# A change to a kernel

A Trainium2 kernel in raw Bass. Each change is traced through the code before it is run; then its result is given, and at the end why.

## The inputs

From the reference program:

~~~python
kernel_name = 'mk_macaron_d1_jaxref_r4_d1dc18'
~~~

The reference program's inputs, by name, type and shape:

~~~text
L0_attn_x: float32 [16, 512, 256]
L0_attn_Wq: float32 [256, 256]
L0_attn_bq: float32 [256]
L0_attn_Wk: float32 [256, 256]
L0_attn_bk: float32 [256]
L0_attn_Wv: float32 [256, 256]
L0_attn_bv: float32 [256]
L0_attn_Wo: float32 [256, 256]
L0_attn_bo: float32 [256]
L0_ffn_sim_matrix: float32 [256, 16]
L0_ffn_gates: float32 [16]
L0_ffn_q_proj: float32 [16, 256, 64]
L0_ffn_k_proj: float32 [16, 256, 64]
L0_ffn_v_proj: float32 [16, 256, 64]
L0_ffn_o_proj: float32 [16, 64, 256]
~~~

## The kernel

This version passes the check below. Parts that the changes do not touch are left out, as marked.

~~~python
from contextlib import ExitStack
import concourse.bass as bass
from concourse import mybir
F32 = mybir.dt.float32
ALU = mybir.AluOpType
ACT = mybir.ActivationFunctionType
ds = bass.ds
P = 128
NB, T, D = 16, 512, 256
KC = D // P
TPB = T // P
TILES = NB * TPB
H, HD = 16, D // 16
HG = 4
GROUPS = H // HG
STEPS = NB * GROUPS
UNITS = HG * TPB
E, ED = 16, 64
QKV = 3 * ED
TOPK = 31
ROUNDS = (TOPK + 7) // 8
LAST = TOPK - 8 * (ROUNDS - 1) - 1
SLOTS = 16
RING = 8
TOP_LAG, EXP_LAG, MASK_LAG, OUT_LAG, PV_LAG, CTX_LAG = 3, 4, 5, 6, 7, 8
RINGE = 4
LAG_B = 5
LAG_A = 5
RINGX = 10
CHUNKS = E // 2
CTXW = HG * (HD + 1)
BIG = 3.0e38
MASKED = -1.0e30
START = {"a": 3, "b": 0}
BANK = {
    "ctxT": (-1, 2), "x": (0, 1), "hT": (2, 2), "lg": (3, 1),
    "ch0": (8, 1), "ch1": (8, 2), "ch2": (9, 1), "ch3": (9, 2), "ch4": (10, 1), "ch5": (10, 2), "ch6": (11, 1),
    "ch7": (11, 2), "qkT": (13, 1), "sc": (13, 2), "pT": (16, 2), "pv": (17, 1), "mixT0": (18, 1),
    "mixT1": (18, 2), "y": (19, 1), "xn": (21, 2),
}
ONLY_A, ONLY_B = ("ctxT", "x"), ("xn",)
def fill(job, key, t, last=False):
    keys = [k for k in BANK if k not in (ONLY_B if job == "a" else ONLY_A)]
    def time(k):
        return 2 * BANK[k][0] + BANK[k][1]
    own = keys.index(key)
    after = 0 if last else sum(time(k) + 2 * SLOTS < time(key) for k in keys)
    still = 0 if isinstance(t, int) and t == 0 else sum(time(k) - 2 * SLOTS > time(key) for k in keys)
    return t * len(keys) + (own + after - still)
def fills(job):
    return TILES * (len(BANK) - len(ONLY_B if job == "a" else ONLY_A))
def build(nc, x, wqk, bqk, wv, bv, wo, bo, sim, gates, wf, wof, out):
    with ExitStack() as ctx:
        def sb(name, *shape):
            return ctx.enter_context(nc.sbuf_tensor(name, list(shape), F32))
        def bank(name):
            return ctx.enter_context(nc.psum_tensor(name, [P, 512], F32))
        def sem(name):
            return ctx.enter_context(nc.semaphore(name))
        ident = sb("ident", P, P)
        ident2 = sb("ident2", P, P)
        ones = sb("ones", P, P)
        minus_half = sb("minus_half", P, E)
        minus_one = sb("minus_one", P, E)
        simg = sb("simg", P, E)
        maskw = sb("maskw", P, (2 * TPB - 1) * P)
        wo_sb = sb("wo_sb", P, KC, D)
        bo_row = sb("bo_row", 1, D)
        wf_sb = sb("wf_sb", P, KC, E * QKV)
        wof_sb = sb("wof_sb", P, E * ED // P, D)
        simn = sb("simn", P, KC, E)
        simsq = sb("simsq", P, KC, E)
        simr = sb("simr", P, E)
        gate_row = sb("gate_row", 1, 4, E)
        sig = sb("sig", P, E)
        wqk_cur = sb("wqk_cur", P, 2 * KC, P)
        bqk_cur = sb("bqk_cur", P, 2)
# ... lines 78 to 81 left out
        QT = sb("QT", P, T)
        KT = sb("KT", P, T)
        VT = sb("VT", HG * HD, T)
        V1 = sb("V1", P, TPB, HG, 2 * HD)
        cT = sb("cT", P, P)
        S = sb("S", P, RING, T)
        W = sb("W", P, 2, T)
        M8 = sb("M8", P, RING, 8 * ROUNDS)
        NM = sb("NM", P, RING, 1)
        MK = sb("MK", P, T)
        EX = sb("EX", P, RINGE, T)
# ... lines 93 to 98 left out
        class Job:
            def __init__(self, n):
# ... lines 101 to 145 left out
                self.mixT = sb(f"mixT_{n}", P, E * ED // P, P)
        jobs = {n: Job(n) for n in "ab"}
        for n, J in jobs.items():
            J.F = bank(f"pF{n}")
            J.sem = {k: sem(f"{k}_{n}") for k in (
                "full", "read",
                "x_in", "x_sum", "x_mean", "x_sq", "x_eps", "x_rstd", "x_bias", "h_norm", "h_sq", "h_guard",
                "h_rinv", "lg", "lg_top", "lg_pair", "lg_repl", "gate", "gate_exp", "gate_em", "gate_sum",
                "gate_rec", "rw", "qkv_add", "qk_ready", "v_ready", "sc_max", "sc_nmax", "sc_exp",
                "sc_rec", "rw_sum", "mix")}
        jobs["a"].sem.update({k: sem(k) for k in ("ctx_rec", "ctx_norm", "out_st")})
        jobs["b"].sem.update({k: sem(k) for k in ("y_mean", "y_sq", "y_eps", "y_rstd", "y_bias", "xn_norm")})
        y = sb("y", P, D)
        smy = sb("smy", P, 1)
# ... lines 160 to 163 left out
        vex = sb("vex", P, 1)
        xn = sb("xn", P, D)
        pS = [bank("pS0"), bank("pS1")]
        pT = [bank("pT0"), bank("pT1")]
        pO = bank("pO")
        pG = bank("pG")
# ... lines 170 to 199 left out
        PASSES = 2 * ROUNDS - 1
        TH = 8 * (ROUNDS - 1) + LAST
        block = ctx.enter_context(nc.Block())
        def wait(eng, s, v):
            if not isinstance(v, int) or v > 0:
                eng.wait_ge(s, v)
        def held(eng, *counts):
            for s, v in counts:
                wait(eng, s, v)
            eng.sem_inc(s_passed[eng.engine], 1)
# ... lines 210 to 230 left out
        def both(a, b, j):
            out = []
            for n, (t, before) in (("a", a), ("b", b)):
                if before is not None:
                    out.append((jobs[n], before, j - START[n] + SLOTS, t is None))
                if t is not None:
                    out.append((jobs[n], t, j - START[n], False))
            return out
        def masked(eng, s, l):
            if l < 0:
                s, l = s - 1, l + UNITS
            if isinstance(s, int) and s < 0:
                return
            if l % HG == HG - 1:
                wait(eng, s_prd, s * TPB + (l // HG + 1))
            else:
                wait(eng, s_pr, s * (UNITS - TPB) + (l // HG * (HG - 1) + l % HG + 1))
        def lagged(s, j, lag, attn, prev):
            if (j >= lag and not attn) or (j < lag and not prev):
                return None
            return s * UNITS + (j - lag)
        x_t = x.rearrange("b (n p) d -> (b n) p d", p=P)
        out_t = out.rearrange("b (n p) d -> (b n) p d", p=P)
        LOADS = 6
        @block.sync
        def _(sp):
            sp.dma_start(simn[:], sim.rearrange("(c p) e -> p c e", p=P)).then_inc(s_ld, 16)
            sp.dma_start(gate_row[:, 0, :], gates).then_inc(s_ld, 16)
            sp.dma_start(jobs["b"].x[:, 0:D], x_t[0]).then_inc(jobs["b"].sem["x_in"], 16)
            sp.dma_start(wf_sb[:], wf).then_inc(s_ld, 16)
            sp.dma_start(wof_sb[:], wof).then_inc(s_ld, 16)
            sp.dma_start(wo_sb[:], wo).then_inc(s_ld, 16)
            sp.dma_start(bo_row[:], bo).then_inc(s_ld, 16)
            def step(sp, s, attn, prev, a, b, nx):
                if nx is not None:
# ... lines 266 to 277 left out
                    last = isinstance(s, int) and s >= STEPS - LAG_B or (
                        s is not None and not isinstance(s, int) and s.min_val >= STEPS - LAG_B)
                    sp.wait_ge(jobs["b"].sem["read"],
                               fills("b") if last else fill("b", "xn", nb * TPB + TPB - 1) + 1)
                    sp.dma_start(xnT[:], xnT_all[:, ds((nb % 2) * KC * T, KC * T)]
                                 .rearrange("p (c t) -> p c t", c=KC)).then_inc(s_xc, 16)
                t, before = b
                if t is not None:
                    J = jobs["b"]
                    if before is not None:
                        sp.wait_ge(J.sem["full"], fill("b", "y", before) + 1)
                    sp.dma_start(J.x[:, ds((t + 1) % 2 * D, D)], x_t[ds((t + 1) % TILES, 1)]
                                 .rearrange("a p d -> (a p) d")).then_inc(J.sem["x_in"], 16)
                t, before = a
                if before is not None:
                    J = jobs["a"]
                    sp.wait_ge(J.sem["read"], fill("a", "y", before, t is None) + 1)
                    sp.dma_start(out_t[ds(before, 1)].rearrange("a p d -> (a p) d"), y[:]
                                 ).then_inc(J.sem["out_st"], 16)
            emit(sp, step)
            sp.wait_ge(jobs["a"].sem["out_st"], 16 * TILES)
            sp.wait_ge(jobs["b"].sem["x_in"], 16 * (TILES + 1))
        @block.tensor
        def _(pe):
            pe.wait_ge(s_ld, 16 * LOADS)
            pe.wait_ge(s_cst, 3)
            pe.wait_ge(s_simsq, 1)
            for c in range(KC):
                mm = nc.tensor.matmul(pG[:, 0:E], ones[:], simsq[:, c, :], start=c == 0, stop=c == KC - 1)
            mm.then_inc(s_simps, 1)
            pe.wait_ge(s_grec, 1)
            nc.tensor.matmul(pO[:, 0:E], ones[0:1, :], gate_row[:, 3, :], start=True, stop=True).then_inc(s_gps, 1)
            pe.wait_ge(s_simr, 1)
            pe.wait_ge(s_sig, 1)
            pe.wait_ge(s_simn, 1)
            pe.wait_ge(s_ini, 4)
            def x_add(F, two, src, t, ring):
                return nc.tensor.matmul(F[:, 0:D], (ident2 if two else ident)[:], src[:, ds((t % ring) * D, D)],
                                        start=False, stop=True)
            def ffn(J, t, r, part, last):
                q = J.sem
                F = J.F
                key = [k for k in BANK if BANK[k] == (r, part) and k not in (ONLY_B if J.n == "a" else ONLY_A)]
                if not key:
                    return
                key = key[0]
                ready = {"ctxT": ("ctx_norm", t + 1), "hT": ("h_norm", t + 1), "qkT": ("qk_ready", t + 1),
                         "pT": ("sc_exp", t + 1), "pv": ("v_ready", t + 1), "mixT0": ("mix", t + 1),
                         "xn": ("xn_norm", t + 1), "x": ("read", None), "y": ("read", None)}.get(key)
                waits = []
                if ready and ready[1] is not None:
                    waits.append((q[ready[0]], ready[1]))
                if key == "x":
                    waits.append((jobs["b"].sem["read"], fill("b", "y", t) + 1))
                waits.append((q["read"], fill(J.n, key, t, last)))
                if key == "qkT":
                    held(pe, *waits)
                else:
                    for w in waits:
                        wait(pe, *w)
                if key == "ctxT":
                    cn = ctxn[:].rearrange("p g h d -> p (g h d)")
                    for c in range(KC):
                        mm = nc.tensor.transpose(F[:, c * P:(c + 1) * P], cn[:, c * P:(c + 1) * P], ident[:])
                if key == "x":
                    for c in range(KC):
                        nc.tensor.matmul(F[:, 0:D], ctxT[:, c, :], wo_sb[:, c, :], start=c == 0, stop=False)
                    nc.tensor.matmul(F[:, 0:D], ones[0:1, :], bo_row[:], start=False, stop=False)
                    mm = x_add(F, False, x1r, t, RINGX)
                if key == "hT":
                    for c in range(KC):
                        mm = nc.tensor.transpose(F[:, c * P:(c + 1) * P], J.h[:, c * P:(c + 1) * P], ident[:])
                if key == "lg":
                    for c in range(KC):
                        mm = nc.tensor.matmul(F[:, 0:E], J.hT[:, c, :], simn[:, c, :], start=c == 0,
                                              stop=c == KC - 1)
                if key[:2] == "ch":
                    w = 2 * QKV
                    at = int(key[2:]) * w
                    for c in range(KC):
                        mm = nc.tensor.matmul(F[:, 0:w], J.hT[:, c, :], wf_sb[:, c, at:at + w],
                                              start=c == 0, stop=c == KC - 1)
                if key == "qkT":
                    for c in range(2):
                        mm = nc.tensor.transpose(F[0:ED, c * P:(c + 1) * P], J.qk[:, c * ED:(c + 1) * ED], ident[:])
                if key == "sc":
                    nc.tensor.matmul(F[:, :], J.qT[0:ED, :], J.kT[0:ED, :], start=True, stop=False)
                    mm = nc.tensor.matmul(F[:, :], ident[:], maskw[:, ds((TPB - 1 - t % TPB) * P, T)],
                                          start=False, stop=True)
                if key == "pT":
                    for c in range(TPB):
                        mm = nc.tensor.transpose(F[:, c * P:(c + 1) * P], J.Pf[:, c * P:(c + 1) * P], ident[:])
                if key == "pv":
                    for c in range(TPB):
                        mm = nc.tensor.matmul(F[:, 0:ED], J.PTf[:, c * P:(c + 1) * P], J.vall[:, c, :],
# ... lines 373 to 378 left out
                if key == "y":
                    for c in range(E * ED // P):
                        nc.tensor.matmul(F[:, 0:D], J.mixT[:, c, :], wof_sb[:, c, :], start=c == 0, stop=False)
                    mm = x_add(F, True, J.x, t, 2)
                if key == "xn":
                    for c in range(KC):
                        mm = nc.tensor.transpose(F[:, c * P:(c + 1) * P], xn[:, c * P:(c + 1) * P], ident[:])
                mm.then_inc(q["full"], 1)
            def step(pe, s, attn, prev, a, b, nx):
                for j in range(SLOTS):
# ... lines 389 to 405 left out
                    if u is not None:
# ... lines 407 to 409 left out
                        for c in range(TPB):
                            mm = nc.tensor.transpose(pT[lj % 2][:, c * P:(c + 1) * P],
                                                     EX[:, lj % RINGE, c * P:(c + 1) * P], ident[:])
                        mm.then_inc(s_pt, 1)
# ... lines 414 to 443 left out
                        pe.wait_ge(s_w, 64 * (nx + 1))
                        pe.wait_ge(s_xc, 16 * (nx + 1))
                        if attn:
                            pe.wait_ge(s_ve, s + 1)
                        for c in range(KC):
                            mm = nc.tensor.matmul(pG[:, :], wqk_cur[:, c, :], xnT[:, c, :], start=c == 0,
                                                  stop=c == KC - 1)
                        mm.then_inc(s_qp, 1)
                    if nx is not None and j == 15:
                        pe.wait_ge(s_qe, nx + 1)
                        for c in range(KC):
                            mm = nc.tensor.matmul(pG[:, :], wqk_cur[:, KC + c, :], xnT[:, c, :], start=c == 0,
                                                  stop=c == KC - 1)
                        mm.then_inc(s_kp, 1)
            emit(pe, step)
        @block.scalar
        def _(act):
            act.wait_ge(s_ld, 16 * LOADS)
            nc.scalar.activation(gate_row[:, 1, :], gate_row[:, 0, :], ACT.Exp, scale=-1.0).then_inc(s_gexp, 1)
            act.wait_ge(s_gps, 1)
            nc.scalar.copy(sig[:], pO[:, 0:E]).then_inc(s_sig, 1)
            def ffn(J, t, r, part, last):
                q = J.sem
                F = J.F
                x_now = J.x[:, ds((t % 2) * D, D)]
                if J.n == "b" and (r, part) == (0, 1):
                    held(act, (q["x_in"], (t + 1) * 16))
                    nc.scalar.activation(J.junk[:], x_now, ACT.Copy, accum_out=J.sm[:]).then_inc(q["x_sum"], 1)
                if (r, part) == (1, 1):
                    held(act, (q["x_mean"], t + 1))
                    nc.scalar.activation(J.junk[:], x_now, ACT.Square, bias=J.mn[:], accum_out=J.vs[:]
                                         ).then_inc(q["x_sq"], 1)
                if (r, part) == (2, 1):
                    held(act, (q["x_bias"], t + 1))
                    nc.scalar.activation(J.h[:], x_now, ACT.Identity, scale=J.rstd[:], bias=J.nmr[:]
                                         ).then_inc(q["h_norm"], 1)
                    act.wait_ge(q["h_norm"], t + 1)
                    nc.scalar.activation(J.junk[:], J.h[:], ACT.Square, accum_out=J.ss[:]).then_inc(q["h_sq"], 1)
                if (r, part) == (6, 1):
                    act.wait_ge(q["gate"], 7 * t + 7)
                    nc.scalar.activation(J.eg[:], J.RL[:], ACT.Exp, bias=J.nv[:]).then_inc(q["gate_exp"], 1)
                if (r, part) == (7, 1):
                    act.wait_ge(q["gate_em"], t + 1)
                    nc.scalar.activation(J.junk[:, 0:E], J.em[:], ACT.Copy, accum_out=J.gs[:]
                                         ).then_inc(q["gate_sum"], 1)
                if (r, part) == (16, 1):
                    act.wait_ge(q["sc_nmax"], t + 1)
                    nc.scalar.activation(J.Pf[:], J.Sr[:], ACT.Exp, bias=J.nm[:], scale=ED ** -0.5,
                                         accum_out=J.rs[:]).then_inc(q["sc_exp"], 1)
                if J.n == "b" and (r, part) == (20, 1):
                    held(act, (q["y_mean"], t + 1))
                    nc.scalar.activation(J.junk[:], x1r[:, ds((t % RINGX) * D, D)], ACT.Square, bias=mny[:],
                                         accum_out=vsy[:]).then_inc(q["y_sq"], 1)
                if J.n == "b" and (r, part) == (21, 1):
                    held(act, (q["y_bias"], t + 1))
                    nc.scalar.activation(xn[:], x1r[:, ds((t % RINGX) * D, D)], ACT.Identity, scale=rstdx[:],
                                         bias=nmrx[:]).then_inc(q["xn_norm"], 1)
                key = [k for k in BANK if BANK[k] == (r, part) and k not in (ONLY_B if J.n == "a" else ONLY_A)]
                if not key:
                    return
                key = key[0]
                waits = [(q["full"], fill(J.n, key, t, last) + 1)]
                if key == "lg":
                    waits.append((q["h_rinv"], t + 1))
                if key == "ch0":
                    waits.append((q["rw"], t + 1))
                if key == "y" and J.n == "a":
                    waits.append((q["out_st"], t * 16))
                if key == "xn" and (not isinstance(t, int) and t.min_val >= LAG_B or isinstance(t, int) and
                                    t >= LAG_B):
                    waits.append((s_xc, (t - LAG_B + 1) * 16))
                held(act, *waits) if key in ("x", "y", "xn") else [wait(act, *w) for w in waits]
                two = F[:, 0:D].rearrange("p (c t) -> p c t", c=KC)
                if key == "ctxT":
                    ins = nc.scalar.copy(ctxT[:], two)
                if key == "x":
                    ins = nc.scalar.activation(x_now, F[:, 0:D], ACT.Copy, accum_out=J.sm[:])
                if key == "hT":
                    ins = nc.scalar.copy(J.hT[:], two)
                if key == "lg":
                    ins = nc.scalar.activation(J.Lr[:], F[:, 0:E], ACT.Copy, scale=J.rinv[:])
                if key[:2] == "ch":
                    for k in range(2):
                        e = 2 * int(key[2:]) + k
                        ins = nc.scalar.activation(J.MX[:, e, :], F[:, k * QKV:(k + 1) * QKV], ACT.Copy,
                                                   scale=J.rw[:, e:e + 1])
                if key == "qkT":
                    nc.scalar.copy(J.qT[0:ED, :], F[0:ED, 0:P])
                    ins = nc.scalar.copy(J.kT[0:ED, ds((t % TPB) * P, P)], F[0:ED, P:2 * P])
                if key == "sc":
                    ins = nc.scalar.copy(J.Sr[:], F[:])
                if key == "pT":
                    ins = nc.scalar.copy(J.PTf[:], F[:])
                if key == "pv":
                    ins = nc.scalar.copy(J.att[:], F[:, 0:ED])
                if key[:4] == "mixT":
                    k = 4 * int(key[4:])
                    ins = nc.scalar.copy(J.mixT[:, k:k + 4, :], F[:].rearrange("p (c t) -> p c t", c=4))
                if key == "y":
                    if J.n == "a":
                        ins = nc.scalar.activation(y[:], F[:, 0:D], ACT.Copy, scale=0.5)
                    else:
                        ins = nc.scalar.activation(x1r[:, ds((t % RINGX) * D, D)], F[:, 0:D], ACT.Copy,
                                                   scale=0.5, accum_out=smy[:])
                if key == "xn":
                    off = ((t // TPB) % 2) * (KC * T) + (t % TPB) * P
                    for c in range(KC):
                        ins = nc.scalar.copy(xnT_all[:, ds(off + c * T, P)], F[:, c * P:(c + 1) * P])
                ins.then_inc(q["read"], 1)
            def step(act, s, attn, prev, a, b, nx):
                for j in range(SLOTS):
# ... lines 555 to 566 left out
                    if lagged(s, j, CTX_LAG, attn, prev) is not None and (j - CTX_LAG) % HG == HG - 1:
                        lq = (j - CTX_LAG) % SLOTS // HG
                        ls = s if j >= CTX_LAG else s - 1
                        if not isinstance(ls, int) and ls.min_val >= LAG_A or isinstance(ls, int) and ls >= LAG_A:
                            act.wait_ge(jobs["a"].sem["ctx_norm"], ls - LAG_A + 1)
                        act.wait_ge(s_ot, ls * TPB + lq + 1)
                        nc.scalar.copy(ctxr[:, ds((ls // GROUPS) % 2, 1), ds(ls % GROUPS, 1),
# ... lines 574 to 579 left out
                    if u is not None:
                        lj = (j - OUT_LAG) % SLOTS
                        act.wait_ge(s_pt, u + 1)
                        wait(act, s_pv, u - 1)
                        nc.scalar.copy(PTs[:, lj % 2, :], pT[lj % 2][:]).then_inc(s_pe, 1)
                    for J, t, r, last in both(a, b, j):
                        ffn(J, t, r, 2, last)
# ... lines 587 to 606 left out
                        nc.scalar.activation(KT[:], pG[:], ACT.Identity, bias=bqk_cur[:, 1:2]).then_inc(s_ke, 1)
            emit(act, step)
        @block.vector
        def _(dve):
            nc.vector.memset(V1[:], 0.0).then_inc(s_ini, 1)
            dve.wait_ge(s_ini, 1)
            nc.vector.memset(V1[:, :, :, HD:HD + 1], 1.0)
            for n in "ab":
                J = jobs[n]
                nc.vector.memset(J.mr8[:], BIG)
                nc.vector.memset(J.kT[:], 0.0)
                ins = nc.vector.memset(J.vall[:], 0.0)
                ins.then_inc(s_ini, 1)
            dve.wait_ge(s_ld, 16 * LOADS)
            nc.vector.tensor_tensor(simsq[:], simn[:], simn[:], ALU.mult).then_inc(s_simsq, 1)
            dve.wait_ge(s_gexp, 1)
            nc.vector.tensor_scalar(gate_row[:, 2, :], gate_row[:, 1, :], 1.0, None, ALU.add).then_inc(s_gadd, 1)
            dve.wait_ge(s_gadd, 1)
            nc.vector.reciprocal(gate_row[:, 3, :], gate_row[:, 2, :]).then_inc(s_grec, 1)
            dve.wait_ge(s_simps, 1)
            nc.vector.tensor_scalar(simg[:], pG[:, 0:E], 1e-24, None, ALU.max).then_inc(s_simg, 1)
            dve.wait_ge(s_simr, 1)
            for c in range(KC):
                ins = nc.vector.tensor_tensor(simn[:, c, :], simn[:, c, :], simr[:], ALU.mult)
            ins.then_inc(s_simn, 1)
            dve.wait_ge(s_ini, 3)
            nc.vector.memset(M8[:], 0.0).then_inc(s_ini, 1)
            dve.wait_ge(s_ini, 4)
            dve.wait_ge(s_cst, 3)
            nc.vector.memset(M8[:], 0.0).then_inc(s_const, 1)
            dve.wait_ge(s_sig, 1)
            def ffn(J, t, r, last):
                q = J.sem
                if J.n == "a" and r == -3:
                    held(dve, (s_o, (t // TPB) * (GROUPS * TPB) + GROUPS * TPB))
                    nc.vector.reciprocal(crec[:], ctxr[:, ds((t // TPB) % 2, 1), :, ds((t % TPB) * CTXW, CTXW)]
                                         .rearrange("p a g (h e) -> p (a g) h e", h=HG)[:, :, :, HD]
                                         ).then_inc(q["ctx_rec"], 1)
                if r == 4:
                    wait(dve, q["read"], fill(J.n, "lg", t) + 1)
                    nc.vector.tensor_tensor(J.L[:], J.Lr[:], sig[:], ALU.subtract).then_inc(q["lg"], 1)
                    held(dve, (q["lg"], t + 1))
                    nc.vector.max(J.v8[:], J.L[:]).then_inc(q["lg_top"], 1)
                    dve.wait_ge(q["lg_top"], t + 1)
                    nc.vector.tensor_copy(J.mr8[:, 0:2], J.v8[:, 0:2]).then_inc(q["lg_pair"], 1)
                    held(dve, (q["lg_pair"], t + 1))
                    nc.vector.match_replace(J.R[:], J.mr8[:], J.L[:], -BIG).then_inc(q["lg_repl"], 1)
                if r == 14:
                    held(dve, (q["read"], fill(J.n, "sc", t) + 1))
                    nc.vector.reduce_max(J.mxr[:], J.Sr[:], axis=mybir.AxisListType.X).then_inc(q["sc_max"], 1)
            def keep(s, j, attn, prev):
                v = lagged(s, j, MASK_LAG + 1, attn, prev)
                l = (j - MASK_LAG - 1) % SLOTS
                if v is None or l % HG != HG - 1:
                    return
                dve.wait_ge(s_ex, v + 1)
                nc.vector.scalar_tensor_tensor(
                    out=EX[:, l % RINGE, :], in0=S[:, l % RING, :], scalar=M8[:, l % RING, TH:TH + 1],
                    in1=EX[:, l % RINGE, :], op0=ALU.is_ge, op1=ALU.mult).then_inc(s_prd, 1)
            def step(dve, s, attn, prev, a, b, nx):
                for j in range(SLOTS):
                    u = lagged(s, j, TOP_LAG, attn, prev)
                    if j % 2 == 1:
                        if u is None and prev and j < MASK_LAG + 1:
                            dve.wait_ge(s_tk, s * UNITS * PASSES)
                        keep(s, j, attn, prev)
                    if u is not None and j % 2 == 1:
                        done = u * PASSES
                        r0 = (j - TOP_LAG) % RING
                        src = [S[:, r0 + i, :] for i in range(2)]
                        for k in range(PASSES):
                            if k == 2:
                                dve.wait_ge(s_tk, done + 2)
                                nc.vector.tensor_scalar(NM[:, r0:r0 + 2, 0], M8[:, r0:r0 + 2, 0], -HD ** -0.5, None,
                                                        ALU.mult).then_inc(s_nm, 1)
                            for i in range(2):
                                m = M8[:, r0 + i, k // 2 * 8:k // 2 * 8 + 8]
                                if k == 0:
                                    held(dve, (s_ev, u + i + 1))
                                else:
                                    held(dve, (s_tk, done + 2 * k + i - 1))
                                if k % 2 == 0:
                                    nc.vector.max(m, src[i]).then_inc(s_tk, 1)
                                else:
                                    to = W[:, i, :]
                                    nc.vector.match_replace(to, m, src[i], -BIG).then_inc(s_tk, 1)
# ... lines 693 to 697 left out
        def _(pool):
            nc.gpsimd.memset(ident[:], 0.0).then_inc(s_cst, 1)
            nc.gpsimd.memset(ones[:], 1.0)
            nc.gpsimd.memset(minus_half[:], -0.5)
            nc.gpsimd.memset(minus_one[:], -1.0)
            nc.gpsimd.memset(maskw[:], 0.0).then_inc(s_cst, 1)
            pool.wait_ge(s_cst, 2)
            nc.gpsimd.affine_select(out=maskw[:], in_=maskw[:], compare_op=ALU.is_ge, fill=MASKED,
                                    base=(TPB - 1) * P, pattern=[[-1, (2 * TPB - 1) * P]], channel_multiplier=1)
            nc.gpsimd.affine_select(out=ident2[:], in_=ident[:], compare_op=ALU.not_equal, fill=2.0, base=0,
                                    pattern=[[-1, P]], channel_multiplier=1)
            nc.gpsimd.affine_select(out=ident[:], in_=ident[:], compare_op=ALU.not_equal, fill=1.0, base=0,
                                    pattern=[[-1, P]], channel_multiplier=1).then_inc(s_cst, 1)
            pool.wait_ge(s_cst, 3)
            pool.wait_ge(s_simg, 1)
            nc.gpsimd.tensor_tensor(simr[:], simg[:], minus_half[:], ALU.pow).then_inc(s_simr, 1)
            def rstd(src, v1, v2, op1, op2, guarded, out, src_ready, guard_ready, out_ready, t):
                held(pool, (src_ready, t + 1))
                ops = (op1,) if op2 is None else (op1, op2)
                nc.gpsimd.tensor_scalar(guarded[:], src[:], v1, v2, *ops).then_inc(guard_ready, 1)
                pool.wait_ge(guard_ready, t + 1)
                nc.gpsimd.tensor_tensor(out[:], guarded[:], minus_half[:, 0:1], ALU.pow).then_inc(out_ready, 1)
            def ffn(J, t, r, last):
                q = J.sem
                if J.n == "a" and r == -2:
                    held(pool, (q["ctx_rec"], t + 1))
                    c = ctxr[:, ds((t // TPB) % 2, 1), :, ds((t % TPB) * CTXW, CTXW)].rearrange(
                        "p a g (h e) -> p (a g) h e", h=HG)
                    nc.gpsimd.tensor_tensor(ctxn[:], c[:, :, :, 0:HD],
                                            crec[:].unsqueeze(3).broadcast_to([P, GROUPS, HG, HD]),
                                            ALU.mult).then_inc(q["ctx_norm"], 1)
                if r == 0:
                    held(pool, (q["x_sum"], t + 1) if J.n == "b" else (q["read"], fill("a", "x", t) + 1))
                    nc.gpsimd.tensor_scalar(J.mn[:], J.sm[:], -1.0 / D, None, ALU.mult).then_inc(q["x_mean"], 1)
                if r == 1:
                    rstd(J.vs, 1.0 / D, 1e-5, ALU.mult, ALU.add, J.ve, J.rstd, q["x_sq"], q["x_eps"],
                         q["x_rstd"], t)
                    held(pool, (q["x_rstd"], t + 1))
                    nc.gpsimd.tensor_scalar(J.nmr[:], J.mn[:], J.rstd[:], None, ALU.mult).then_inc(q["x_bias"], 1)
                if r == 2:
                    rstd(J.ss, 1e-24, None, ALU.max, None, J.ve, J.rinv, q["h_sq"], q["h_guard"], q["h_rinv"], t)
                if r == 5:
                    g = q["gate"]
                    pool.wait_ge(q["lg_repl"], t + 1)
                    nc.gpsimd.tensor_tensor(J.fb[:], J.R[:], J.L[:], ALU.subtract).then_inc(g, 1)
                    nc.gpsimd.tensor_scalar(J.na[:], J.v8[:, 0:1], 0.0, None, ALU.is_le).then_inc(g, 1)
                    nc.gpsimd.tensor_scalar(J.pos[:], J.L[:], 0.0, None, ALU.is_gt).then_inc(g, 1)
                    nc.gpsimd.tensor_scalar(J.RL[:], J.L[:], 0.0, None, ALU.max).then_inc(g, 1)
                    nc.gpsimd.tensor_scalar(J.nv[:], J.v8[:, 0:1], 0.0, -1.0, ALU.max, ALU.mult).then_inc(g, 1)
                    held(pool, (g, 7 * t + 5))
                    nc.gpsimd.tensor_scalar(J.fb2[:], J.fb[:], 0.0, J.na[:], ALU.is_lt, ALU.mult).then_inc(g, 1)
                    pool.wait_ge(g, 7 * t + 6)
                    nc.gpsimd.tensor_tensor(J.mk[:], J.fb2[:], J.pos[:], ALU.add).then_inc(g, 1)
                if r == 6:
                    pool.wait_ge(q["gate"], 7 * t + 7)
                    pool.wait_ge(q["gate_exp"], t + 1)
                    nc.gpsimd.tensor_tensor(J.em[:], J.eg[:], J.mk[:], ALU.mult).then_inc(q["gate_em"], 1)
                if r == 7:
                    pool.wait_ge(q["gate_sum"], t + 1)
                    nc.gpsimd.tensor_tensor(J.rgs[:], J.gs[:], minus_one[:, 0:1], ALU.pow).then_inc(q["gate_rec"], 1)
                    held(pool, (q["gate_rec"], t + 1))
                    nc.gpsimd.tensor_scalar(J.rw[:], J.em[:], J.rgs[:], None, ALU.mult).then_inc(q["rw"], 1)
                if r in (10, 11, 12):
                    k = r - 9
                    pool.wait_ge(q["read"], fill(J.n, f"ch{2 * k + 1}", t) + 1)
                    if k > 1:
                        pool.wait_ge(q["qkv_add"], 4 * t + k - 1)
                    nc.gpsimd.tensor_tensor(J.MX[:, 0:4, :], J.MX[:, 0:4, :], J.MX[:, 4 * k:4 * k + 4, :], ALU.add
                                            ).then_inc(q["qkv_add"], 1)
                if r == 12:
                    pool.wait_ge(q["qkv_add"], 4 * t + 3)
                    nc.gpsimd.tensor_tensor(J.MX[:, 0:2, :], J.MX[:, 0:2, :], J.MX[:, 2:4, :], ALU.add
                                            ).then_inc(q["qkv_add"], 1)
                    pool.wait_ge(q["qkv_add"], 4 * t + 4)
                    nc.gpsimd.tensor_tensor(J.qk[:], J.MX[:, 0, 0:2 * ED], J.MX[:, 1, 0:2 * ED], ALU.add
                                            ).then_inc(q["qk_ready"], 1)
                    nc.gpsimd.tensor_tensor(J.vall[:, ds(t % TPB, 1), :].rearrange("p a d -> p (a d)"),
                                            J.MX[:, 0, 2 * ED:QKV], J.MX[:, 1, 2 * ED:QKV], ALU.add
                                            ).then_inc(q["v_ready"], 1)
                if r == 15:
                    held(pool, (q["sc_max"], t + 1))
                    nc.gpsimd.tensor_scalar(J.nm[:], J.mxr[:], -ED ** -0.5, None, ALU.mult).then_inc(q["sc_nmax"], 1)
                if r == 16:
                    pool.wait_ge(q["sc_exp"], t + 1)
                    nc.gpsimd.tensor_tensor(J.rrs[:], J.rs[:], minus_one[:, 0:1], ALU.pow).then_inc(q["sc_rec"], 1)
                    held(pool, (q["sc_rec"], t + 1))
                    nc.gpsimd.tensor_scalar(J.rwn[:], J.rw[:], J.rrs[:], None, ALU.mult).then_inc(q["rw_sum"], 1)
                if r == 17:
                    pool.wait_ge(q["read"], fill(J.n, "pv", t, last) + 1)
                    pool.wait_ge(q["rw_sum"], t + 1)
                    nc.gpsimd.tensor_tensor(J.mix[:], J.att[:].unsqueeze(1).broadcast_to([P, E, ED]),
                                            J.rwn[:].unsqueeze(2).broadcast_to([P, E, ED]), ALU.mult
                                            ).then_inc(q["mix"], 1)
                if J.n == "b" and r == 19:
                    held(pool, (q["read"], fill("b", "y", t, last) + 1))
                    nc.gpsimd.tensor_scalar(mny[:], smy[:], -1.0 / D, None, ALU.mult).then_inc(q["y_mean"], 1)
                if J.n == "b" and r == 20:
                    rstd(vsy, 1.0 / D, 1e-5, ALU.mult, ALU.add, vex, rstdx, q["y_sq"], q["y_eps"], q["y_rstd"], t)
                    held(pool, (q["y_rstd"], t + 1))
                    nc.gpsimd.tensor_scalar(nmrx[:], mny[:], rstdx[:], None, ALU.mult).then_inc(q["y_bias"], 1)
            def step(pool, s, attn, prev, a, b, nx):
                for j in range(SLOTS):
                    u = lagged(s, j, MASK_LAG, attn, prev)
                    lj = (j - MASK_LAG) % SLOTS
                    if u is not None and lj % HG < HG - 1:
                        n = (s if j >= MASK_LAG else s - 1) * (UNITS - TPB) + (lj // HG * (HG - 1) + lj % HG)
                        held(pool, (s_pr, n), (s_tk, u * PASSES + (2 * PASSES - 1 if lj % 2 == 0 else PASSES)))
                        nc.gpsimd.tensor_scalar(MK[:], S[:, lj % RING, :], M8[:, lj % RING, TH:TH + 1], None,
                                                ALU.is_ge).then_inc(s_ge, 1)
                        pool.wait_ge(s_ge, n + 1)
                        pool.wait_ge(s_ex, u + 1)
                        nc.gpsimd.tensor_tensor(EX[:, lj % RINGE, :], MK[:], EX[:, lj % RINGE, :], ALU.mult
                                                ).then_inc(s_pr, 1)
                    for J, t, r, last in both(a, b, j):
                        ffn(J, t, r, last)
            emit(pool, step)
def kernel(**inputs):
    import numpy as np
    import concourse.bacc as bacc
    from concourse.bass_utils import run_bass_kernel_spmd as run
    v = {k.replace("L0_", ""): np.ascontiguousarray(a) for k, a in inputs.items()}
    def heads(w):
        w = w.reshape(GROUPS, HG, HD, -1)
        w = np.concatenate([w, np.zeros_like(w)], axis=2)
        return w.reshape(GROUPS, P, -1)
    def by_chunk(w):
        return w.reshape(-1, P, w.shape[-1]).transpose(1, 0, 2)
    wq, wk = (heads(v[n]).transpose(0, 2, 1).reshape(GROUPS, KC, P, P) for n in ("attn_Wq", "attn_Wk"))
    arrays = {
        "x": v["attn_x"],
        "wqk": np.concatenate([wq, wk], axis=1).transpose(0, 2, 1, 3),
        "bqk": np.concatenate([heads(v["attn_bq"]), heads(v["attn_bk"])], axis=2),
        "wv": v["attn_Wv"].T.reshape(KC, P, GROUPS, HG * HD).transpose(2, 1, 0, 3),
        "bv": v["attn_bv"].reshape(GROUPS, HG * HD, 1),
        "wo": by_chunk(v["attn_Wo"].T),
# ... lines 833 to 841 left out
    args = [nc.dram_tensor(f"in_{k}", a.shape, mybir.dt.from_np(a.dtype), kind="ExternalInput").ap()
            for k, a in arrays.items()]
    out = nc.dram_tensor("out_y", (NB, T, D), F32, kind="ExternalOutput").ap()
# ... lines 845 to 848 left out
~~~

## The check

Each version is built for the chip and then run in the instruction-level simulator with its race detector on. The run must end, and the outputs must be finite and agree with the reference within bounds. A version can fail by a data race, a semaphore race, a deadlock, NaN or inf, wrong values, a read of memory that it has not written, or a refusal by the build. The simulator fills memory that was never written with NaN and refuses most reads of bytes that still belong to an earlier tile.

## Change 1, to the kernel above

~~~diff
--- before.py
+++ after.py
@@ -31,12 +31,12 @@
 CTXW = HG * (HD + 1)
 BIG = 3.0e38
 MASKED = -1.0e30
-START = {"a": 3, "b": 0}
+START = {"a": 4, "b": 0}
 BANK = {
     "ctxT": (-1, 2), "x": (0, 1), "hT": (2, 2), "lg": (3, 1),
-    "ch0": (8, 1), "ch1": (8, 2), "ch2": (9, 1), "ch3": (9, 2), "ch4": (10, 1), "ch5": (10, 2), "ch6": (11, 1),
-    "ch7": (11, 2), "qkT": (13, 1), "sc": (13, 2), "pT": (16, 2), "pv": (17, 1), "mixT0": (18, 1),
-    "mixT1": (18, 2), "y": (19, 1), "xn": (21, 2),
+    "ch0": (9, 1), "ch1": (9, 2), "ch2": (10, 1), "ch3": (10, 2), "ch4": (11, 1), "ch5": (11, 2), "ch6": (12, 1),
+    "ch7": (12, 2), "qkT": (14, 1), "sc": (14, 2), "pT": (18, 2), "pv": (19, 1), "mixT0": (20, 1),
+    "mixT1": (20, 2), "y": (21, 1), "xn": (23, 2),
 }
 ONLY_A, ONLY_B = ("ctxT", "x"), ("xn",)
 def fill(job, key, t, last=False):
@@ -328,7 +328,7 @@
                 if ready and ready[1] is not None:
                     waits.append((q[ready[0]], ready[1]))
                 if key == "x":
-                    waits.append((jobs["b"].sem["read"], fill("b", "y", t) + 1))
+                    waits.append((jobs["b"].sem["y_sq"], t + 1))
                 waits.append((q["read"], fill(J.n, key, t, last)))
                 if key == "qkT":
                     held(pe, *waits)
@@ -479,22 +479,22 @@
                                          ).then_inc(q["h_norm"], 1)
                     act.wait_ge(q["h_norm"], t + 1)
                     nc.scalar.activation(J.junk[:], J.h[:], ACT.Square, accum_out=J.ss[:]).then_inc(q["h_sq"], 1)
-                if (r, part) == (6, 1):
+                if (r, part) == (7, 1):
                     act.wait_ge(q["gate"], 7 * t + 7)
                     nc.scalar.activation(J.eg[:], J.RL[:], ACT.Exp, bias=J.nv[:]).then_inc(q["gate_exp"], 1)
-                if (r, part) == (7, 1):
+                if (r, part) == (8, 1):
                     act.wait_ge(q["gate_em"], t + 1)
                     nc.scalar.activation(J.junk[:, 0:E], J.em[:], ACT.Copy, accum_out=J.gs[:]
                                          ).then_inc(q["gate_sum"], 1)
-                if (r, part) == (16, 1):
+                if (r, part) == (18, 1):
                     act.wait_ge(q["sc_nmax"], t + 1)
                     nc.scalar.activation(J.Pf[:], J.Sr[:], ACT.Exp, bias=J.nm[:], scale=ED ** -0.5,
                                          accum_out=J.rs[:]).then_inc(q["sc_exp"], 1)
-                if J.n == "b" and (r, part) == (20, 1):
+                if J.n == "b" and (r, part) == (22, 1):
                     held(act, (q["y_mean"], t + 1))
                     nc.scalar.activation(J.junk[:], x1r[:, ds((t % RINGX) * D, D)], ACT.Square, bias=mny[:],
                                          accum_out=vsy[:]).then_inc(q["y_sq"], 1)
-                if J.n == "b" and (r, part) == (21, 1):
+                if J.n == "b" and (r, part) == (23, 1):
                     held(act, (q["y_bias"], t + 1))
                     nc.scalar.activation(xn[:], x1r[:, ds((t % RINGX) * D, D)], ACT.Identity, scale=rstdx[:],
                                          bias=nmrx[:]).then_inc(q["xn_norm"], 1)
@@ -642,7 +642,7 @@
                     nc.vector.reciprocal(crec[:], ctxr[:, ds((t // TPB) % 2, 1), :, ds((t % TPB) * CTXW, CTXW)]
                                          .rearrange("p a g (h e) -> p (a g) h e", h=HG)[:, :, :, HD]
                                          ).then_inc(q["ctx_rec"], 1)
-                if r == 4:
+                if r == 5:
                     wait(dve, q["read"], fill(J.n, "lg", t) + 1)
                     nc.vector.tensor_tensor(J.L[:], J.Lr[:], sig[:], ALU.subtract).then_inc(q["lg"], 1)
                     held(dve, (q["lg"], t + 1))
@@ -651,7 +651,7 @@
                     nc.vector.tensor_copy(J.mr8[:, 0:2], J.v8[:, 0:2]).then_inc(q["lg_pair"], 1)
                     held(dve, (q["lg_pair"], t + 1))
                     nc.vector.match_replace(J.R[:], J.mr8[:], J.L[:], -BIG).then_inc(q["lg_repl"], 1)
-                if r == 14:
+                if r == 17:
                     held(dve, (q["read"], fill(J.n, "sc", t) + 1))
                     nc.vector.reduce_max(J.mxr[:], J.Sr[:], axis=mybir.AxisListType.X).then_inc(q["sc_max"], 1)
             def keep(s, j, attn, prev):
@@ -736,7 +736,7 @@
                     nc.gpsimd.tensor_scalar(J.nmr[:], J.mn[:], J.rstd[:], None, ALU.mult).then_inc(q["x_bias"], 1)
                 if r == 2:
                     rstd(J.ss, 1e-24, None, ALU.max, None, J.ve, J.rinv, q["h_sq"], q["h_guard"], q["h_rinv"], t)
-                if r == 5:
+                if r == 6:
                     g = q["gate"]
                     pool.wait_ge(q["lg_repl"], t + 1)
                     nc.gpsimd.tensor_tensor(J.fb[:], J.R[:], J.L[:], ALU.subtract).then_inc(g, 1)
@@ -748,23 +748,23 @@
                     nc.gpsimd.tensor_scalar(J.fb2[:], J.fb[:], 0.0, J.na[:], ALU.is_lt, ALU.mult).then_inc(g, 1)
                     pool.wait_ge(g, 7 * t + 6)
                     nc.gpsimd.tensor_tensor(J.mk[:], J.fb2[:], J.pos[:], ALU.add).then_inc(g, 1)
-                if r == 6:
+                if r == 7:
                     pool.wait_ge(q["gate"], 7 * t + 7)
                     pool.wait_ge(q["gate_exp"], t + 1)
                     nc.gpsimd.tensor_tensor(J.em[:], J.eg[:], J.mk[:], ALU.mult).then_inc(q["gate_em"], 1)
-                if r == 7:
+                if r == 8:
                     pool.wait_ge(q["gate_sum"], t + 1)
                     nc.gpsimd.tensor_tensor(J.rgs[:], J.gs[:], minus_one[:, 0:1], ALU.pow).then_inc(q["gate_rec"], 1)
                     held(pool, (q["gate_rec"], t + 1))
                     nc.gpsimd.tensor_scalar(J.rw[:], J.em[:], J.rgs[:], None, ALU.mult).then_inc(q["rw"], 1)
-                if r in (10, 11, 12):
-                    k = r - 9
+                if r in (11, 12, 13):
+                    k = r - 10
                     pool.wait_ge(q["read"], fill(J.n, f"ch{2 * k + 1}", t) + 1)
                     if k > 1:
                         pool.wait_ge(q["qkv_add"], 4 * t + k - 1)
                     nc.gpsimd.tensor_tensor(J.MX[:, 0:4, :], J.MX[:, 0:4, :], J.MX[:, 4 * k:4 * k + 4, :], ALU.add
                                             ).then_inc(q["qkv_add"], 1)
-                if r == 12:
+                if r == 13:
                     pool.wait_ge(q["qkv_add"], 4 * t + 3)
                     nc.gpsimd.tensor_tensor(J.MX[:, 0:2, :], J.MX[:, 0:2, :], J.MX[:, 2:4, :], ALU.add
                                             ).then_inc(q["qkv_add"], 1)
@@ -774,24 +774,24 @@
                     nc.gpsimd.tensor_tensor(J.vall[:, ds(t % TPB, 1), :].rearrange("p a d -> p (a d)"),
                                             J.MX[:, 0, 2 * ED:QKV], J.MX[:, 1, 2 * ED:QKV], ALU.add
                                             ).then_inc(q["v_ready"], 1)
-                if r == 15:
+                if r == 17:
                     held(pool, (q["sc_max"], t + 1))
                     nc.gpsimd.tensor_scalar(J.nm[:], J.mxr[:], -ED ** -0.5, None, ALU.mult).then_inc(q["sc_nmax"], 1)
-                if r == 16:
+                if r == 18:
                     pool.wait_ge(q["sc_exp"], t + 1)
                     nc.gpsimd.tensor_tensor(J.rrs[:], J.rs[:], minus_one[:, 0:1], ALU.pow).then_inc(q["sc_rec"], 1)
                     held(pool, (q["sc_rec"], t + 1))
                     nc.gpsimd.tensor_scalar(J.rwn[:], J.rw[:], J.rrs[:], None, ALU.mult).then_inc(q["rw_sum"], 1)
-                if r == 17:
+                if r == 19:
                     pool.wait_ge(q["read"], fill(J.n, "pv", t, last) + 1)
                     pool.wait_ge(q["rw_sum"], t + 1)
                     nc.gpsimd.tensor_tensor(J.mix[:], J.att[:].unsqueeze(1).broadcast_to([P, E, ED]),
                                             J.rwn[:].unsqueeze(2).broadcast_to([P, E, ED]), ALU.mult
                                             ).then_inc(q["mix"], 1)
-                if J.n == "b" and r == 19:
+                if J.n == "b" and r == 21:
                     held(pool, (q["read"], fill("b", "y", t, last) + 1))
                     nc.gpsimd.tensor_scalar(mny[:], smy[:], -1.0 / D, None, ALU.mult).then_inc(q["y_mean"], 1)
-                if J.n == "b" and r == 20:
+                if J.n == "b" and r == 22:
                     rstd(vsy, 1.0 / D, 1e-5, ALU.mult, ALU.add, vex, rstdx, q["y_sq"], q["y_eps"], q["y_rstd"], t)
                     held(pool, (q["y_rstd"], t + 1))
                     nc.gpsimd.tensor_scalar(nmrx[:], mny[:], rstdx[:], None, ALU.mult).then_inc(q["y_bias"], 1)
~~~

### Trace

1. Hunks in order.
- `START["a"]` goes 3→4. `BANK` moves ch0..ch7 one slot later, to (9,1)..(12,2). It moves qkT/sc to r=14, pT to (18,2), pv to (19,1), mixT to r=20, y to (21,1) and xn to (23,2). This re-times the shared bank `J.F` and alters the `full`/`read` counts from `fill`.
- PE key "x": the wait on b's `read` becomes `y_sq >= t + 1`; it guards `x1r`.
- ACT: gate_exp at 7, gate_sum at 8, sc_exp at 18, y_sq at 22, xn_norm at 23.
- DVE: gate top-k at r=5, sc_max at r=17.
- Pool: gate at 6, 7, 8; qkv adds at 11, 12, 13; nm at 17; rwn at 18; mix at 19; y_mean at 21; y_bias at 22.
- No shape or operand changes.

2. Does `fill` still match the issue order? Times are 2r+part. For a: ctxT 0, x 1, hT 6, lg 7, ch0..ch7 19..26, qkT 29, sc 30, pT 38, pv 39, mixT0 41, mixT1 42, y 43. For b, xn is 48. Adding 32 to the next tile's keys gives ctxT 32, x 33, hT 38, lg 39, ch0 51. Two ties appear: the old tile's pT with the next hT (38), and pv with lg (39). `fill` uses strict `<` and `>`, so on a tie the older tile counts first. `both` appends `before` ahead of `t`, and PE and ACT then meet the older key first. The visible ACT part-2 loop walks `both` in that order. The counts agree.

3. Steady numbers for a (19 keys): pT has index 12 and after = 2 (ctxT, x), giving 19t+14. The next hT is 19(t+1)+2−4 = 19t+17 (still: pv, mixT0, mixT1, y). Between them that would leave 19t+15 and 19t+16. Recount of hT: `time(k) - 32 > 6` means time above 38, which is pv, mixT0, mixT1, y, so 4; its own index is 2.

4. pT's index needs correction. BANK holds ctxT, x, hT, lg, eight ch, qkT, sc, pT, pv, mixT0, mixT1, y, xn, which is 20, so a has 19. Index of pT: ctxT 0, x 1, hT 2, lg 3, ch0..7 4..11, qkT 12, sc 13, pT 14. So pT is 19t+16 and hT is 19t+17: adjacent. Next pv is 19t+15+3 = 19t+18, and lg is 19t+19+3−3 = 19t+19. mixT0 is 19t+16+4 = 19t+20. The sequence is gapless.

5. Last tile. b has 18 keys, y index 16. With `last` false, y gets after = 2 (hT, lg), so `fill("b","y",63)+1` = 63·18+19 = 1153, while `fills("b")` is 1152. Would anything wait for 1153? The old PE line for key "x" would have, and that is the line replaced. Pool y_mean passes `last`, SP's a-store passes `t is None`, and SP's x load uses `before` only when `t` exists. SP's xn wait switches to `fills("b")`. Pool's pv wait passes `last`. lg, ch and sc have after = 0, since their times are at most 32. No unreachable count remains.

6. Does `y_sq >= t+1` cover the write of `x1r`? ACT writes `x1r` at key y and increments `read`. Pool's y_mean waits on that count, and ACT holds Square on `y_mean`. `y_sq` therefore implies the write completed. Only ACT increments it, once per tile, and it reaches 64. Closed.

7. Ring reuse: `x1r` has ten slots. ACT's later write for tile t+10 follows its own wait on a's `full` for tile t if a lags b by ten tiles; LAG_A and LAG_B are 5 each, and `emit` is left out. The write sits at slot j=5 of b's `before`, the PE read at j=4 of an earlier step. The one-slot shift does not cross that.

8. Gate chain: lg (3,1) → DVE 5 → pool 6 → ACT (7,1) → pool 7 → ACT (8,1) → pool 8 → ch0 (9,1) waiting on `rw`. Each waits on an earlier or same-slot producer that does not wait back. `rw` is rewritten at slot 24 and last read by pool at 18. The ACT reads in ch0..7 precede the next gate_sum that pool awaits.

9. Adds: pool r=11, k=1 waits for ch3 at (10,2) and reads MX 4:8; r=12 waits for ch5 (11,2); r=13 waits for ch7 (12,2). qkT (14,1) waits on `qk_ready`. `vall` for t+1 is written at slot 29, after pool at r=19 has waited for pv's read. Closed.

10. Attention of the gate path: sc (14,2) writes Sr; DVE r=17 waits for that read; pool r=17 waits on `sc_max`; ACT (18,1) waits on `sc_nmax`; PE pT (18,2) waits on `sc_exp`. Can pool and DVE in one slot lock? DVE in slot j waits on `s_ev`, `s_ex` and `read`, supplied by ACT. With MASK_LAG 5 and RING 8, the pool masks behind those belong to earlier slots. Pool slot j does not feed DVE slot j. Sr is rewritten at slot 30, after ACT's exp waited for pool and thus for DVE. Every r stays within −4..27 for a and 0..31 for b, so no stage is lost.

11. `J.junk` on b: y_sq now lands in slot 6, after h_sq (slot 2), whose completion ACT saw through `h_rinv` at lg. gate_sum in slot 8 writes junk after slot 7's `y_bias` wait, which implies y_sq. Ordered.

12. xn: b reads it at j=7. SP waits on it before loading `xnT`, and PE's K projection at j=15 and the Q one before it wait on `s_xc`. The Q slot is in omitted lines. SP then waits for a's y at j=9 with no backward dependence. ACT's xn wait `(t - LAG_B + 1) * 16` concerns loads of earlier steps.

13. START 4: crec at j=1, ctxn at j=2, ctxT at j=3, x at j=4. ACT's `ctxr` copy at j=11 waits for `ctx_norm` of the tile normalised at j=2; copies at j=3 and 7 need the previous one. `s_o` completes at j=7 of the step before. Closed.

14. The total of `held` calls is unchanged. The riskiest new access is PE reading `x1r` behind `y_sq`, closed by `held(act, (q["y_mean"], t + 1))`. No fault follows from the printed lines; the forecast is a pass.

Verdict before the run: it passes the check (chance of passing: 86 in 100).

### Result

The version passed the check.

## Why change 1 passed

A near version deadlocked:

~~~text
DeadlockException: Deadlock detected!
simulate(): machine quiescent with 6 timeline(s) still parked — deadlock:
  The program has branches, so an instruction said to be still to come may never run.
  Core 0: PE is stuck at I-3444 (RegisterAlu, just before kernel.py:344): read_b (Sem133) is 1152 and must be >= 1153. Everything found on this core that adds to it has run; ACT I-5662 (TensorCopy, kernel.py:551) is the last in program order.
[cut]
~~~

From that version to this one:

~~~diff
--- before.py
+++ after.py
@@ -329,5 +329,5 @@
                     waits.append((q[ready[0]], ready[1]))
                 if key == "x":
-                    waits.append((jobs["b"].sem["read"], fill("b", "y", t) + 1))
+                    waits.append((jobs["b"].sem["y_sq"], t + 1))
                 waits.append((q["read"], fill(J.n, key, t, last)))
                 if key == "qkT":
~~~

The place most easily broken is the PE wait for key "x", which guards `x1r`. Job b has 18 keys, so its `read` ends at 64·18 = 1152. With `y` at (21, 1), time 43, both `hT` (6+32 = 38) and `lg` (7+32 = 39) fall before it. Without `last`, `fill("b", "y", 63) + 1` is 63·18+16+2+1 = 1153, counting two fills of a tile 64 that never comes. The near version waits for that: `read_b` "is 1152 and must be >= 1153", and everything found that adds to it has run. In the original kernel `y` had time 39. `lg`'s 39 < 39 was false, so the count was 1152, just reachable.

This version waits on `(jobs["b"].sem["y_sq"], t + 1)`, one increment per tile, 64 for the last. ACT issues that Square only after `held(act, (q["y_mean"], t + 1))`. Pool issues y_mean only after b's `read` count for `y`, called with `last`, so the `x1r` write has completed. The other `read` waits reaching a final-tile `y` or `pv` pass `last`, or SP uses `fills("b")`. The deciding rule, that a wait must not exceed all increments its semaphore gets, is shown by the code and the message.

On a chip. No chip run of this version is shown, and a pass in the simulator leaves that open.

The trace in hindsight. The forecast was right. Steps 5 and 6 decided it: step 5 computed 1153 against 1152 and named the replaced line, and step 6 showed that `y_sq` covers the write. Step 3 is false in "pT has index 12" and "19t+14": the index is 14 and the fill 19t+16, as step 4 corrects. Step 12 is false where "PE's K projection at j=15" is said to wait on `s_xc`: its wait is `pe.wait_ge(s_qe, nx + 1)`, and only the earlier Q projection waits on `s_xc`. Steps 7 and 13 lean on the left-out `emit` for how far a lags, and step 10 on left-out lines for what frees S. The pass settles these doubts for the simulator only.

To carry over. When a pipeline stage is moved and a wait count includes the next tile's increments, recompute that count for the last tile against the semaphore's total. A per-tile semaphore of a stage that already waited for the write avoids the overcount, provided the chain back to that write is traced.
